# Last-tile tail of the DLRM tower kernel: Gram blocks evacuated in bank pairs, layer-1 output halves shared by two engines, and layer-2 results and bias placed in other PSUM banks

A Trainium2 kernel in raw Bass, reviewed for correctness before it was run.

## The reference

~~~python
import numpy as np
import jax
import jax.numpy as jnp
def _softmax(x, axis=-1):
    return jax.nn.softmax(x, axis=axis)
def _gelu(x):
    return jax.nn.gelu(x, approximate=True)
def _silu(x):
    return jax.nn.silu(x)
def _sigmoid(x):
    return jax.nn.sigmoid(x)
def _layernorm(x, axis=-1, eps=1e-05):
    m = jnp.mean(x, axis=axis, keepdims=True)
    v = jnp.var(x, axis=axis, keepdims=True)
    return (x - m) / jnp.sqrt(v + eps)
def _scatter_add(tgt, idx, src, axis=0):
    return tgt.at[idx].add(src)
def _segment_sum(src, seg, n):
    return jax.ops.segment_sum(src, seg, n)
kernel_name = 'mk_dlrm_tower_d1_rec_r8_3b22b2'
def setup_inputs(seed: int=0):
    np.random.seed(seed)
    _w = jnp.asarray
    def _rec_inputs():
        import jax
        import jax.numpy as jnp
        _tk = jax.random.key(seed)
        dense_ctx = jax.random.normal(jax.random.fold_in(_tk, 190), (2048, 16), jnp.float32)
        ids = jnp.stack([jax.random.randint(jax.random.fold_in(_tk, 200 + f), (2048,), 0, v, jnp.int32) for f, v in enumerate([1000, 12500, 1250, 125000, 12500, 1000, 1000, 12500, 1250, 12500, 1250, 12500, 12500, 12500, 1250, 1000, 12500, 12500, 1000, 1000, 1000, 1000, 1000, 1000, 1000, 1000, 1000])], axis=1)
        tbl_0 = 0.05 * jax.random.normal(jax.random.fold_in(_tk, 500 + 0), (1000, 128), jnp.float32)
        tbl_1 = 0.05 * jax.random.normal(jax.random.fold_in(_tk, 500 + 1), (12500, 128), jnp.float32)
        tbl_2 = 0.05 * jax.random.normal(jax.random.fold_in(_tk, 500 + 2), (1250, 128), jnp.float32)
        tbl_3 = 0.05 * jax.random.normal(jax.random.fold_in(_tk, 500 + 3), (125000, 128), jnp.float32)
        tbl_4 = 0.05 * jax.random.normal(jax.random.fold_in(_tk, 500 + 4), (12500, 128), jnp.float32)
        tbl_5 = 0.05 * jax.random.normal(jax.random.fold_in(_tk, 500 + 5), (1000, 128), jnp.float32)
        tbl_6 = 0.05 * jax.random.normal(jax.random.fold_in(_tk, 500 + 6), (1000, 128), jnp.float32)
        tbl_7 = 0.05 * jax.random.normal(jax.random.fold_in(_tk, 500 + 7), (12500, 128), jnp.float32)
        tbl_8 = 0.05 * jax.random.normal(jax.random.fold_in(_tk, 500 + 8), (1250, 128), jnp.float32)
        tbl_9 = 0.05 * jax.random.normal(jax.random.fold_in(_tk, 500 + 9), (12500, 128), jnp.float32)
        tbl_10 = 0.05 * jax.random.normal(jax.random.fold_in(_tk, 500 + 10), (1250, 128), jnp.float32)
        tbl_11 = 0.05 * jax.random.normal(jax.random.fold_in(_tk, 500 + 11), (12500, 128), jnp.float32)
        tbl_12 = 0.05 * jax.random.normal(jax.random.fold_in(_tk, 500 + 12), (12500, 128), jnp.float32)
        tbl_13 = 0.05 * jax.random.normal(jax.random.fold_in(_tk, 500 + 13), (12500, 128), jnp.float32)
        tbl_14 = 0.05 * jax.random.normal(jax.random.fold_in(_tk, 500 + 14), (1250, 128), jnp.float32)
        tbl_15 = 0.05 * jax.random.normal(jax.random.fold_in(_tk, 500 + 15), (1000, 128), jnp.float32)
        tbl_16 = 0.05 * jax.random.normal(jax.random.fold_in(_tk, 500 + 16), (12500, 128), jnp.float32)
        tbl_17 = 0.05 * jax.random.normal(jax.random.fold_in(_tk, 500 + 17), (12500, 128), jnp.float32)
        tbl_18 = 0.05 * jax.random.normal(jax.random.fold_in(_tk, 500 + 18), (1000, 128), jnp.float32)
        tbl_19 = 0.05 * jax.random.normal(jax.random.fold_in(_tk, 500 + 19), (1000, 128), jnp.float32)
        tbl_20 = 0.05 * jax.random.normal(jax.random.fold_in(_tk, 500 + 20), (1000, 128), jnp.float32)
        tbl_21 = 0.05 * jax.random.normal(jax.random.fold_in(_tk, 500 + 21), (1000, 128), jnp.float32)
        tbl_22 = 0.05 * jax.random.normal(jax.random.fold_in(_tk, 500 + 22), (1000, 128), jnp.float32)
        tbl_23 = 0.05 * jax.random.normal(jax.random.fold_in(_tk, 500 + 23), (1000, 128), jnp.float32)
        tbl_24 = 0.05 * jax.random.normal(jax.random.fold_in(_tk, 500 + 24), (1000, 128), jnp.float32)
        tbl_25 = 0.05 * jax.random.normal(jax.random.fold_in(_tk, 500 + 25), (1000, 128), jnp.float32)
        tbl_26 = 0.05 * jax.random.normal(jax.random.fold_in(_tk, 500 + 26), (1000, 128), jnp.float32)
        _rk = jax.random.fold_in(_tk, 7)
        W_top1 = 0.0161733 * jax.random.normal(jax.random.fold_in(_tk, 801), (3823, 512), jnp.float32)
        W_top2 = 0.0441942 * jax.random.normal(jax.random.fold_in(_tk, 802), (512, 256), jnp.float32)
        W_top3 = 0.0625 * jax.random.normal(jax.random.fold_in(_tk, 803), (256, 1), jnp.float32)
        b_top1 = jnp.zeros((512,), jnp.float32)
        b_top2 = jnp.zeros((256,), jnp.float32)
        return (dense_ctx, ids, tbl_0, tbl_1, tbl_2, tbl_3, tbl_4, tbl_5, tbl_6, tbl_7, tbl_8, tbl_9, tbl_10, tbl_11, tbl_12, tbl_13, tbl_14, tbl_15, tbl_16, tbl_17, tbl_18, tbl_19, tbl_20, tbl_21, tbl_22, tbl_23, tbl_24, tbl_25, tbl_26, W_top1, b_top1, W_top2, b_top2, W_top3)
    dense_ctx, ids, tbl_0, tbl_1, tbl_2, tbl_3, tbl_4, tbl_5, tbl_6, tbl_7, tbl_8, tbl_9, tbl_10, tbl_11, tbl_12, tbl_13, tbl_14, tbl_15, tbl_16, tbl_17, tbl_18, tbl_19, tbl_20, tbl_21, tbl_22, tbl_23, tbl_24, tbl_25, tbl_26, W_top1, b_top1, W_top2, b_top2, W_top3 = _rec_inputs()
    def _L0_rec_setup():
        import jax, jax.numpy as jnp
        import numpy as np
        NUM_FEATURES = 27
        FEATURE_DIM = 128
        BATCH = 2048
        _TRIU_I, _TRIU_J = np.triu_indices(NUM_FEATURES, k=1)
        key = jax.random.key(seed)
        embeddings = jax.random.normal(key, (BATCH, NUM_FEATURES, FEATURE_DIM), dtype=jnp.float32)
        return {'embeddings': embeddings}
    _L0_rec_all = _L0_rec_setup()
    _L0_rec_in = {k: v for k, v in _L0_rec_all.items() if k in ()}
    del _L0_rec_all
    return {'dense_ctx': dense_ctx, 'ids': ids, 'tbl_0': tbl_0, 'tbl_1': tbl_1, 'tbl_2': tbl_2, 'tbl_3': tbl_3, 'tbl_4': tbl_4, 'tbl_5': tbl_5, 'tbl_6': tbl_6, 'tbl_7': tbl_7, 'tbl_8': tbl_8, 'tbl_9': tbl_9, 'tbl_10': tbl_10, 'tbl_11': tbl_11, 'tbl_12': tbl_12, 'tbl_13': tbl_13, 'tbl_14': tbl_14, 'tbl_15': tbl_15, 'tbl_16': tbl_16, 'tbl_17': tbl_17, 'tbl_18': tbl_18, 'tbl_19': tbl_19, 'tbl_20': tbl_20, 'tbl_21': tbl_21, 'tbl_22': tbl_22, 'tbl_23': tbl_23, 'tbl_24': tbl_24, 'tbl_25': tbl_25, 'tbl_26': tbl_26, 'W_top1': W_top1, 'b_top1': b_top1, 'W_top2': W_top2, 'b_top2': b_top2, 'W_top3': W_top3}
def reference(dense_ctx, ids, tbl_0, tbl_1, tbl_2, tbl_3, tbl_4, tbl_5, tbl_6, tbl_7, tbl_8, tbl_9, tbl_10, tbl_11, tbl_12, tbl_13, tbl_14, tbl_15, tbl_16, tbl_17, tbl_18, tbl_19, tbl_20, tbl_21, tbl_22, tbl_23, tbl_24, tbl_25, tbl_26, W_top1, b_top1, W_top2, b_top2, W_top3):
    import jax
    import jax.numpy as jnp
    def _L0_rec_ref(embeddings):
        import jax, jax.numpy as jnp
        import numpy as np
        NUM_FEATURES = 27
        FEATURE_DIM = 128
        BATCH = 2048
        _TRIU_I, _TRIU_J = np.triu_indices(NUM_FEATURES, k=1)
        B = embeddings.shape[0]
        interactions = jnp.einsum('bfd,bgd->bfg', embeddings, embeddings)
        flat_interactions = interactions[:, _TRIU_I, _TRIU_J]
        flat_embeddings = embeddings.reshape(B, -1)
        return jnp.concatenate([flat_embeddings, flat_interactions], axis=1)
    e = jnp.stack([tbl_0[ids[:, 0]], tbl_1[ids[:, 1]], tbl_2[ids[:, 2]], tbl_3[ids[:, 3]], tbl_4[ids[:, 4]], tbl_5[ids[:, 5]], tbl_6[ids[:, 6]], tbl_7[ids[:, 7]], tbl_8[ids[:, 8]], tbl_9[ids[:, 9]], tbl_10[ids[:, 10]], tbl_11[ids[:, 11]], tbl_12[ids[:, 12]], tbl_13[ids[:, 13]], tbl_14[ids[:, 14]], tbl_15[ids[:, 15]], tbl_16[ids[:, 16]], tbl_17[ids[:, 17]], tbl_18[ids[:, 18]], tbl_19[ids[:, 19]], tbl_20[ids[:, 20]], tbl_21[ids[:, 21]], tbl_22[ids[:, 22]], tbl_23[ids[:, 23]], tbl_24[ids[:, 24]], tbl_25[ids[:, 25]], tbl_26[ids[:, 26]]], axis=1)
    z = _L0_rec_ref(e)
    z = z.reshape(z.shape[0], -1)
    h = jnp.concatenate([z, dense_ctx], axis=1)
    h = jnp.maximum(h @ W_top1 + b_top1, 0.0)
    h = jnp.maximum(h @ W_top2 + b_top2, 0.0)
    y = h @ W_top3
    return y
_drawn_inputs = setup_inputs
def setup_inputs(seed=0):
    import zlib
    import numpy as np
    out = dict(_drawn_inputs(seed))
    spreads = {'b_top1': (0.0, 0.1), 'b_top2': (0.0, 0.1)}
    factors = {}
    for name, (base, spread) in spreads.items():
        noise = np.random.default_rng([zlib.crc32(name.encode()), seed]).standard_normal(out[name].shape)
        drawn = base * np.exp(spread * noise) if base else spread * noise
        out[name] = jnp.asarray(drawn.astype(out[name].dtype))
    for name, factor in factors.items():
        out[name] = (out[name] * factor).astype(out[name].dtype)
    return out
~~~

## The kernel before

This version passed the check below.

~~~python
import concourse.bass as bass
from concourse import mybir
from contextlib import ExitStack
def dlrm_tower_kernel(nc, dense_ctx, ids, tables, w_top1, b_top1, w_top2, b_top2, w_top3, out):
    fp32 = mybir.dt.float32
    fp32r = mybir.dt.float32r
    i32 = mybir.dt.int32
    ALU = mybir.AluOpType
    ACT = mybir.ActivationFunctionType
    P = 128
    BATCH, NF = ids.shape
    D = tables[0].shape[1]
    NCTX = dense_ctx.shape[1]
    K1, H1 = w_top1.shape
    H2 = w_top2.shape[1]
    TILES = BATCH // P
    NPAIR = NF * (NF - 1) // 2
    NCOL = NPAIR + NCTX + 1
    assert D == P and K1 == NF * D + NCOL - 1 and H1 == 512 and BATCH % P == 0
    GF = 4
    GROUPS = [list(range(f, min(f + GF, NF))) for f in range(0, NF, GF)]
    NG = len(GROUPS)
    COL_CHUNKS = [(c, min(P, NCOL - c)) for c in range(0, NCOL, P)]
    NCC = len(COL_CHUNKS)
    FULL = NCOL // P
    REST = NCOL - FULL * P
    CHUNK_ENDS = [max(f for f in range(NF) if f * (NF - 1) - f * (f - 1) // 2 < (n + 1) * P)
                  for n in range(FULL)]
    K2 = H1 // P
    PER = H1 // H2
    STAGES = 6
    Q = 32
    NJ = P // Q
    GE = NF + 1
    XW = 2 * GE
    QB = 2
    UNITS = Q // QB
    BANKS = 3
    ctx = ExitStack()
    with ctx:
        def sb(name, shape, dt=fp32):
            return ctx.enter_context(nc.sbuf_tensor(name, shape, dt))
        def ps(name, shape):
            return ctx.enter_context(nc.psum_tensor(name, shape, fp32))
        def sem(name):
            return ctx.enter_context(nc.semaphore(name))
        w_hi = sb("w_hi", [P, NF, H1], fp32r)
        w_lo = sb("w_lo", [P, NF, H1], fp32r)
        w_cols = sb("w_cols", [P, NCC, H1])
        w_2 = sb("w_2", [P, K2, H2])
        emb_x = sb("emb_x", [P, 2, P, Q], fp32r)
        emb = sb("emb", [P, NF * D])
        g_buf = sb("g_buf", [P, 2 * Q * XW])
        gram = sb("gram", [P, NF, NF])
        cols = sb("cols", [P, NCOL])
        ctx_rows = sb("ctx_rows", [P, TILES, NCTX])
        cols_t = sb("cols_t", [P, NCC * P])
        h1 = sb("h1", [P, H1])
        h1_t = sb("h1_t", [P, H1])
        h2 = sb("h2", [P, H2])
        b2_rows = sb("b2_rows", [P, H2])
        w3_rows = sb("w3_rows", [P, H2])
        ident = sb("ident", [P, P])
        idx = sb("idx", [P, TILES, NF], i32)
        idx_first = sb("idx_first", [P, NF], i32)
        y = sb("y", [P, TILES])
        g_raw = g_buf[:, 0:Q * XW].rearrange("p (q n) -> p q n", n=XW)
        g_turned = g_buf[:, Q * XW:2 * Q * XW].rearrange("p (n f) -> p n f", f=Q)
        stage = g_buf[:, 0:STAGES * H1].rearrange("p (s n) -> p s n", s=STAGES)
        ps_t = ps("ps_t", [P, 2, GF * P])
        ps_acc = ps("ps_acc", [P, 2, H1])
        ps_gram = ps("ps_gram", [P, BANKS, 512])
        ps_late = ps("ps_late", [P, 512])
        s_ids = sem("s_ids")
        s_ids_first = sem("s_ids_first")
        s_ctx = sem("s_ctx")
        s_const = sem("s_const")
        s_w_raw = [sem(f"s_w_raw{s}") for s in range(STAGES)]
        s_w_late = sem("s_w_late")
        s_gather = [sem(f"s_gather{g}") for g in range(NG)]
        s_zero = sem("s_zero")
        s_ident = sem("s_ident")
        s_pads = sem("s_pads")
        s_ones = sem("s_ones")
        s_w_hi = sem("s_w_hi")
        s_w_lo = sem("s_w_lo")
        s_pe_t = sem("s_pe_t")
        s_emb_hi = sem("s_emb_hi")
        s_emb_lo = sem("s_emb_lo")
        s_emb_mm = sem("s_emb_mm")
        s_gram = sem("s_gram")
        s_act_raw = sem("s_act_raw")
        s_dve_raw = sem("s_dve_raw")
        s_turned = sem("s_turned")
        s_sum = sem("s_sum")
        s_cols = sem("s_cols")
        s_cols_t = sem("s_cols_t")
        s_cols_out = sem("s_cols_out")
        s_acc = sem("s_acc")
        s_h1 = sem("s_h1")
        s_h1_t = sem("s_h1_t")
        s_h1_out = sem("s_h1_out")
        s_l2 = sem("s_l2")
        s_h2 = sem("s_h2")
        s_y = sem("s_y")
        s_stored = sem("s_stored")
        def emb_part(part, f):
            return emb_x[:, part, :, f]
        def group_part(part, g):
            return emb_x[:, part, :, GROUPS[g][0]:GROUPS[g][-1] + 1]
        def turned_bank(n, g):
            return ps_t[:, n % 2, 0:GF * P].rearrange("p (b f) -> p b f", f=GF)[:, :, 0:len(GROUPS[g])]
        def gram_weights(q):
            return emb_x[:, 0, NJ * q:NJ * (q + 1), :].rearrange("p j f -> p (j f)")
        def gram_stream(q):
            return emb_x[:, :, NJ * q:NJ * (q + 1), 0:GE].rearrange("p x j f -> p j x f")
        def raw_blocks(t, j, k):
            rows = slice(j * Q, (j + 1) * Q)
            bank = (UNITS * t + k) % BANKS
            source = ps_gram[rows, bank, 0:QB * NJ * XW].rearrange("p (q n) -> p q n", q=QB)
            return g_raw[rows, k * QB:(k + 1) * QB, :], source[:, :, j * XW:(j + 1) * XW]
        block = ctx.enter_context(nc.Block())
        @block.sync
        def _(sp):
            def load_weights(c):
                s = c % STAGES
                if c >= STAGES:
                    sp.wait_ge(s_w_lo, c - STAGES + 1)
                sp.dma_start(stage[:, s, :], w_top1[c * P:(c + 1) * P, :]).then_inc(s_w_raw[s], 16)
            sp.dma_start(idx_first[:, :], ids.rearrange("(p t) f -> p t f", t=TILES)[:, 0, :]
                         ).then_inc(s_ids_first, 16)
            for c in range(NF):
                load_weights(c)
                if c == GROUPS[0][-1]:
                    sp.dma_start(idx[:, :, :].rearrange("p t f -> p (t f)"),
                                 ids.rearrange("(p t) f -> p (t f)", t=TILES)).then_inc(s_ids, 16)
            sp.dma_start(w_cols[:, 0:FULL, :], w_top1[NF * D:(NF + FULL) * D, :].rearrange(
                "(c p) n -> p c n", p=P)).then_inc(s_w_late, 16)
            sp.dma_start(w_cols[0:REST - 1, FULL, :], w_top1[(NF + FULL) * D:K1, :]
                         ).then_inc(s_w_late, 16)
            sp.dma_start(w_cols[REST - 1:REST, FULL, :], b_top1.rearrange("(o n) -> o n", o=1)
                         ).then_inc(s_w_late, 16)
            sp.dma_start(w_2[:, :, :], w_top2.rearrange("(k p) n -> p k n", p=P)
                         ).then_inc(s_w_late, 16)
            rows = dense_ctx.rearrange("(q j t) c -> j q (t c)", j=NJ, t=TILES)
            for j in range(NJ):
                sp.dma_start(ctx_rows[j * Q:(j + 1) * Q, :, :].rearrange("p t c -> p (t c)"),
                             rows[j, :, :]).then_inc(s_ctx, 16)
            sp.wait_ge(s_y, TILES)
            sp.dma_start(out.rearrange("(p t) o -> p (t o)", t=TILES),
                         y[:, :]).then_inc(s_stored, 16)
            sp.wait_ge(s_stored, 16)
        @block.gpsimd
        def _(pool):
            pool.memset(ident[:, :], 0.0).then_inc(s_zero, 1)
            pool.wait_ge(s_zero, 1)
            pool.affine_select(out=ident[:, :], in_=ident[:, :], compare_op=ALU.not_equal, fill=1.0,
                               base=0, pattern=[[-1, P]], channel_multiplier=1).then_inc(s_ident, 1)
            pool.wait_ge(s_ids_first, 16)
            for t in range(TILES):
                if t == 1:
                    pool.wait_ge(s_ids, 16)
                for g in range(NG):
                    if t > 0:
                        pool.wait_ge(s_pe_t, NG * (t - 1) + g + 1)
                    for f in GROUPS[g]:
                        rows = idx_first[:, f:f + 1] if t == 0 else idx[:, t, f:f + 1]
                        pool.indirect_dma_start(
                            out=emb[:, f * D:(f + 1) * D], out_offset=None, in_=tables[f],
                            in_offset=bass.IndirectOffsetOnAxis(ap=rows, axis=0)
                        ).then_inc(s_gather[g], 16)
        @block.tensor
        def _(pe):
            def turn_group(t, g):
                n = NG * t + g
                pe.wait_ge(s_gather[g], (t + 1) * 16 * len(GROUPS[g]))
                if n >= 2:
                    pe.wait_ge(s_emb_lo, n - 1)
                for i, f in enumerate(GROUPS[g]):
                    last = pe.transpose(turned_bank(n, g)[:, :, i], emb[:, f * D:(f + 1) * D],
                                        ident[:, :])
                last.then_inc(s_pe_t, 1)
            def multiply(t, f):
                g = f // GF
                if f == 0 and t >= 2:
                    pe.wait_ge(s_h1, t - 1)
                if f == GROUPS[g][0]:
                    pe.wait_ge(s_emb_lo, NG * t + g + 1)
                    if t == 0:
                        pe.wait_ge(s_w_lo, GROUPS[g][-1] + 1)
                acc = ps_acc[:, t % 2, :]
                pe.matmul(acc, emb_part(0, f), w_hi[:, f, :], start=(f == 0), stop=False)
                pe.matmul(acc, emb_part(0, f), w_lo[:, f, :], start=False, stop=False)
                last = pe.matmul(acc, emb_part(1, f), w_hi[:, f, :], start=False, stop=False)
                if f == GROUPS[g][-1]:
                    last.then_inc(s_emb_mm, 1)
            def multiply_group(t, g):
                for f in GROUPS[g]:
                    multiply(t, f)
            def gram_unit(t, k):
                if k == 0:
                    pe.wait_ge(s_emb_lo, NG * t + NG)
                    if t == 0:
                        pe.wait_ge(s_pads, 1)
                n = UNITS * t + k
                if n >= BANKS:
                    m = n - BANKS
                    if m % 2 == 0:
                        pe.wait_ge(s_act_raw, m // 2 + 1)
                    else:
                        pe.wait_ge(s_dve_raw, m // 2 + 1)
                for i in range(QB):
                    q = k * QB + i
                    last = pe.matmul(
                        ps_gram[:, n % BANKS, i * NJ * XW:(i + 1) * NJ * XW],
                        gram_weights(q), gram_stream(q), start=True, stop=True)
                last.then_inc(s_gram, 1)
            def turn_chunk(n, out):
                c, k = COL_CHUNKS[n]
                turned = out[0:k, :].rearrange("p (q j) -> p j q", j=NJ)
                return pe.transpose(turned, cols[:, c:c + k], ident[:, :])
            def multiply_chunk(t, n):
                k = COL_CHUNKS[n][1]
                return pe.matmul(ps_acc[:, t % 2, :], cols_t[0:k, n * P:(n + 1) * P],
                                 w_cols[0:k, n, :], start=False, stop=(n == NCC - 1))
            def turn_columns(t):
                pe.wait_ge(s_cols, t + 1)
                if t > 0:
                    pe.wait_ge(s_h2, t)
                if t == 0:
                    pe.wait_ge(s_ones, 1)
                for n in range(NCC):
                    last = turn_chunk(n, ps_late[:, n * P:(n + 1) * P])
                last.then_inc(s_cols_t, 1)
            def turn_last_chunk(t, n):
                pe.wait_ge(s_cols, t + 1 + n)
                turn_chunk(n, ps_gram[:, n, 0:P]).then_inc(s_cols_t, 1)
            def multiply_columns(t):
                pe.wait_ge(s_cols_out, t + 1)
                if t == 0:
                    pe.wait_ge(s_w_late, 64)
                for n in range(NCC):
                    last = multiply_chunk(t, n)
                last.then_inc(s_acc, 1)
            def multiply_last_chunk(t, n):
                pe.wait_ge(s_cols_out, t + 1 + n)
                last = multiply_chunk(t, n)
                if n == NCC - 1:
                    last.then_inc(s_acc, 1)
            def turn_h1(t):
                pe.wait_ge(s_h1, t + 1)
                for k in range(K2):
                    last = pe.transpose(ps_late[:, k * P:(k + 1) * P], h1[:, k * P:(k + 1) * P],
                                        ident[:, :])
                last.then_inc(s_h1_t, 1)
            def layer_2(t):
                pe.wait_ge(s_h1_out, t + 1)
                for k in range(K2):
                    last = pe.matmul(ps_late[:, 0:H2], h1_t[:, k * P:(k + 1) * P], w_2[:, k, :],
                                     start=(k == 0), stop=(k == K2 - 1))
                last.then_inc(s_l2, 1)
            BEFORE_UNIT = [2, 0, 0, 2, 0, 0, 2, 0, 0, 2, 0, 0, 0, 0, 1, 0]
            assert len(BEFORE_UNIT) == UNITS and sum(BEFORE_UNIT) <= NF - 4 * GF
            pe.wait_ge(s_ident, 1)
            turn_group(0, 0)
            turn_group(0, 1)
            for t in range(TILES - 1):
                multiply_group(t, 0)
                turn_group(t, 2)
                multiply_group(t, 1)
                turn_group(t, 3)
                multiply_group(t, 2)
                if t > 0:
                    turn_columns(t - 1)
                turn_group(t, 4)
                if t > 0:
                    multiply_columns(t - 1)
                multiply_group(t, 3)
                turn_group(t, 5)
                if t > 0:
                    turn_h1(t - 1)
                turn_group(t, 6)
                f = 4 * GF
                for k in range(UNITS):
                    for _ in range(BEFORE_UNIT[k]):
                        multiply(t, f)
                        f += 1
                    gram_unit(t, k)
                    if k in (8, 12):
                        turn_group(t + 1, (k - 8) // 4)
                if t > 0:
                    layer_2(t - 1)
                while f < NF:
                    multiply(t, f)
                    f += 1
            t = TILES - 1
            todo = list(range(NF))
            def multiply_next(count):
                for _ in range(count):
                    multiply(t, todo.pop(0))
            turn_group(t, 2)
            multiply_next(4)
            turn_group(t, 3)
            multiply_next(3)
            turn_group(t, 4)
            multiply_next(2)
            turn_columns(t - 1)
            turn_group(t, 5)
            multiply_columns(t - 1)
            multiply_next(2)
            turn_h1(t - 1)
            turn_group(t, 6)
            layer_2(t - 1)
            for k in range(UNITS):
                if k in (3, 6, 9):
                    multiply_next(2)
                gram_unit(t, k)
            multiply_next(len(todo))
            pe.wait_ge(s_h2, t)
            turn_last_chunk(t, 0)
            turn_last_chunk(t, 1)
            multiply_last_chunk(t, 0)
            multiply_last_chunk(t, 1)
            turn_last_chunk(t, 2)
            multiply_last_chunk(t, 2)
            turn_h1(t)
            layer_2(t)
        @block.scalar
        def _(act):
            def split_weights(c):
                act.wait_ge(s_w_raw[c % STAGES], 16 * (c // STAGES + 1))
                act.activation(w_hi[:, c, :], stage[:, c % STAGES, :],
                               ACT.Copy).then_inc(s_w_hi, 1)
            def split_group(t, g):
                n = NG * t + g
                act.wait_ge(s_pe_t, n + 1)
                if t > 0:
                    act.wait_ge(s_emb_mm, n - NG + 1)
                    act.wait_ge(s_gram, UNITS * t)
                act.activation(group_part(0, g), turned_bank(n, g),
                               ACT.Copy).then_inc(s_emb_hi, 1)
            def take_columns(t):
                act.wait_ge(s_cols_t, t + 1)
                if t > 0:
                    act.wait_ge(s_acc, t)
                act.activation(cols_t[:, 0:FULL * P], ps_late[:, 0:FULL * P], ACT.Copy)
                act.activation(cols_t[0:REST, FULL * P:NCC * P], ps_late[0:REST, FULL * P:NCC * P],
                               ACT.Copy).then_inc(s_cols_out, 1)
            def take_last_columns(t):
                act.wait_ge(s_acc, t)
                for n, (c, k) in enumerate(COL_CHUNKS):
                    act.wait_ge(s_cols_t, t + 1 + n)
                    act.activation(cols_t[0:k, n * P:(n + 1) * P], ps_gram[0:k, n, 0:P],
                                   ACT.Copy).then_inc(s_cols_out, 1)
            def relu_h1(t):
                act.wait_ge(s_acc, t + 1)
                if t > 0:
                    act.wait_ge(s_h1_t, t)
                act.activation(h1[:, :], ps_acc[:, t % 2, :], ACT.Relu).then_inc(s_h1, 1)
            def take_h1(t):
                act.wait_ge(s_h1_t, t + 1)
                if t > 0:
                    act.wait_ge(s_l2, t)
                act.activation(h1_t[:, :], ps_late[:, :], ACT.Copy).then_inc(s_h1_out, 1)
            def take_blocks(t, k):
                act.wait_ge(s_gram, UNITS * t + k + 1)
                if k == 0:
                    if t == 0:
                        act.wait_ge(s_w_lo, NF)
                    else:
                        act.wait_ge(s_turned, t)
                for j in range(NJ):
                    target, source = raw_blocks(t, j, k)
                    last = act.activation(target, source, ACT.Copy)
                last.then_inc(s_act_raw, 1)
            act.dma_start(b2_rows[:, :], b_top2.partition_broadcast(P)).then_inc(s_const, 16)
            act.dma_start(w3_rows[:, :],
                          w_top3.rearrange("k o -> (k o)").partition_broadcast(P)
                          ).then_inc(s_const, 16)
            for t in range(TILES - 1):
                for g in range(NG):
                    if t == 0:
                        for c in GROUPS[g]:
                            split_weights(c)
                    split_group(t, g)
                    if t > 0 and g == 3:
                        take_columns(t - 1)
                    if t > 0 and g == 4:
                        relu_h1(t - 1)
                    if t > 0 and g == 5:
                        take_h1(t - 1)
                for k in range(0, UNITS, 2):
                    take_blocks(t, k)
            t = TILES - 1
            for g in range(5):
                split_group(t, g)
            take_columns(t - 1)
            split_group(t, 5)
            relu_h1(t - 1)
            split_group(t, 6)
            take_h1(t - 1)
            for k in range(0, UNITS, 2):
                take_blocks(t, k)
            take_last_columns(t)
            relu_h1(t)
            take_h1(t)
        @block.vector
        def _(dve):
            def split_weights(c):
                dve.wait_ge(s_w_hi, c + 1)
                dve.tensor_tensor(w_lo[:, c, :], stage[:, c % STAGES, :],
                                  w_hi[:, c, :].bitcast(fp32),
                                  ALU.subtract).then_inc(s_w_lo, 1)
            def split_group(t, g):
                n = NG * t + g
                dve.wait_ge(s_emb_hi, n + 1)
                dve.tensor_tensor(group_part(1, g), turned_bank(n, g),
                                  group_part(0, g).bitcast(fp32),
                                  ALU.subtract).then_inc(s_emb_lo, 1)
            def take_blocks(t, k):
                dve.wait_ge(s_gram, UNITS * t + k + 1)
                if t == 0 and k == 1:
                    dve.wait_ge(s_w_lo, NF)
                for j in range(NJ):
                    target, source = raw_blocks(t, j, k)
                    last = dve.tensor_copy(target, source)
                last.then_inc(s_dve_raw, 1)
            def turn_blocks(t):
                dve.wait_ge(s_act_raw, UNITS // 2 * (t + 1))
                dve.wait_ge(s_dve_raw, UNITS // 2 * (t + 1))
                dve.transpose(g_turned.rearrange("p n f -> p (n f)"),
                              g_raw.rearrange("p q n -> p n q")).then_inc(s_turned, 1)
            def add_parts(t):
                dve.wait_ge(s_turned, t + 1)
                dve.tensor_tensor(gram[:, :, :], g_turned[:, 0:NF, 0:NF],
                                  g_turned[:, GE:GE + NF, 0:NF], ALU.add).then_inc(s_sum, 1)
            def pack_pairs(t, f_from, f_to):
                if f_from == 0:
                    dve.wait_ge(s_sum, t + 1)
                    if t == 0:
                        dve.wait_ge(s_ctx, 16 * NJ)
                    else:
                        dve.wait_ge(s_cols_t, t)
                    dve.tensor_copy(cols[:, NPAIR:NPAIR + NCTX], ctx_rows[:, t, :])
                for f in range(f_from, f_to):
                    c = f * (NF - 1) - f * (f - 1) // 2
                    last = dve.tensor_tensor(cols[:, c:c + NF - 1 - f], gram[:, f + 1:NF, f],
                                             g_turned[:, GE + f, f + 1:NF], ALU.add)
                    if f == NF - 2 or t == TILES - 1 and f in CHUNK_ENDS:
                        last.then_inc(s_cols, 1)
            def layer_3(t):
                if t == 0:
                    dve.wait_ge(s_const, 32)
                dve.wait_ge(s_l2, t + 1)
                dve.tensor_tensor(h2[:, :], ps_late[:, 0:H2], b2_rows[:, :],
                                  ALU.add).then_inc(s_h2, 1)
                dve.wait_ge(s_h2, t + 1)
                dve.scalar_tensor_tensor(out=h2[:, :], in0=h2[:, :], scalar=0.0,
                                         in1=w3_rows[:, :], op0=ALU.max, op1=ALU.mult,
                                         accum_out=y[:, t:t + 1]).then_inc(s_y, 1)
            dve.memset(emb_x[:, :, :, NF:Q].bitcast(fp32), 0.0).then_inc(s_pads, 1)
            dve.memset(cols[:, NCOL - 1:NCOL], 1.0).then_inc(s_ones, 1)
            for t in range(TILES - 1):
                for g in range(NG):
                    if t == 0:
                        for c in GROUPS[g]:
                            split_weights(c)
                    split_group(t, g)
                    if t > 0:
                        if g == 0:
                            turn_blocks(t - 1)
                        if g == 1:
                            add_parts(t - 1)
                            pack_pairs(t - 1, 0, 10)
                        if g == 2:
                            pack_pairs(t - 1, 10, NF - 1)
                            if t > 1:
                                layer_3(t - 2)
                for k in range(1, UNITS, 2):
                    take_blocks(t, k)
            t = TILES - 1
            split_group(t, 0)
            split_group(t, 1)
            turn_blocks(t - 1)
            split_group(t, 2)
            layer_3(t - 2)
            add_parts(t - 1)
            split_group(t, 3)
            pack_pairs(t - 1, 0, NF - 1)
            split_group(t, 4)
            split_group(t, 5)
            split_group(t, 6)
            layer_3(t - 1)
            for k in range(1, UNITS, 2):
                take_blocks(t, k)
            turn_blocks(t)
            add_parts(t)
            pack_pairs(t, 0, NF - 1)
            layer_3(t)
N_TABLES = 27
_INS = (["dense_ctx", "ids"] + [f"tbl_{i}" for i in range(N_TABLES)]
        + ["W_top1", "b_top1", "W_top2", "b_top2", "W_top3"])
def kernel(**inputs):
    import numpy as np
    import concourse.bacc as bacc
    from concourse.bass_utils import run_bass_kernel_spmd
    nc = bacc.Bacc("TRN2", target_bir_lowering=False, num_devices=1)
    arrays, aps = {}, {}
    for name in _INS:
        a = np.ascontiguousarray(inputs[name])
        arrays[f"in_{name}"] = a
        aps[name] = nc.dram_tensor(f"in_{name}", a.shape, mybir.dt.from_np(a.dtype),
                                   kind="ExternalInput").ap()
    batch = inputs["ids"].shape[0]
    out = nc.dram_tensor("out", (batch, 1), mybir.dt.float32, kind="ExternalOutput").ap()
    dlrm_tower_kernel(nc, aps["dense_ctx"], aps["ids"], [aps[f"tbl_{i}"] for i in range(N_TABLES)],
                      aps["W_top1"], aps["b_top1"], aps["W_top2"], aps["b_top2"], aps["W_top3"], out)
    r = run_bass_kernel_spmd(nc, [arrays], core_ids=[0])
    return r.results[0]["out"]
~~~

## The change

The change shortens the serial tail after the last batch tile. `ps_late` becomes the fourth bank of `ps_gram`, so the last tile can produce Gram blocks two banks at a time over three rotating pairs (`pair_banks`), halving the number of evacuation instructions. The ReLU and the transposed copy of `h1` are divided between the Scalar and Vector engines. The layer-2 bias is preloaded into PSUM by a rank-one matmul, and the previous tile's layer 2 goes aside into its own free accumulator bank.

~~~diff
--- before.py
+++ after.py
@@ -35,8 +35,10 @@
     XW = 2 * GE
     QB = 2
     UNITS = Q // QB
     BANKS = 3
+    PAIRS = UNITS // 2
+    HALF = H1 // 2
     ctx = ExitStack()
     with ctx:
         def sb(name, shape, dt=fp32):
             return ctx.enter_context(nc.sbuf_tensor(name, shape, dt))
@@ -63,15 +65,16 @@
         ident = sb("ident", [P, P])
         idx = sb("idx", [P, TILES, NF], i32)
         idx_first = sb("idx_first", [P, NF], i32)
         y = sb("y", [P, TILES])
+        ones = sb("ones", [1, P])
         g_raw = g_buf[:, 0:Q * XW].rearrange("p (q n) -> p q n", n=XW)
         g_turned = g_buf[:, Q * XW:2 * Q * XW].rearrange("p (n f) -> p n f", f=Q)
         stage = g_buf[:, 0:STAGES * H1].rearrange("p (s n) -> p s n", s=STAGES)
         ps_t = ps("ps_t", [P, 2, GF * P])
         ps_acc = ps("ps_acc", [P, 2, H1])
-        ps_gram = ps("ps_gram", [P, BANKS, 512])
-        ps_late = ps("ps_late", [P, 512])
+        ps_gram = ps("ps_gram", [P, BANKS + 1, 512])
+        ps_late = ps_gram[:, BANKS, :]
         s_ids = sem("s_ids")
         s_ids_first = sem("s_ids_first")
         s_ctx = sem("s_ctx")
         s_const = sem("s_const")
@@ -99,8 +102,10 @@
         s_acc = sem("s_acc")
         s_h1 = sem("s_h1")
         s_h1_t = sem("s_h1_t")
         s_h1_out = sem("s_h1_out")
+        s_h1_right = sem("s_h1_right")
+        s_h1_right_out = sem("s_h1_right_out")
         s_l2 = sem("s_l2")
         s_h2 = sem("s_h2")
         s_y = sem("s_y")
         s_stored = sem("s_stored")
@@ -118,8 +123,16 @@
             rows = slice(j * Q, (j + 1) * Q)
             bank = (UNITS * t + k) % BANKS
             source = ps_gram[rows, bank, 0:QB * NJ * XW].rearrange("p (q n) -> p q n", q=QB)
             return g_raw[rows, k * QB:(k + 1) * QB, :], source[:, :, j * XW:(j + 1) * XW]
+        def pair_banks(p):
+            return (ps_gram[:, 0:2, :], ps_gram[:, 2:4, :], ps_t[:, :, :])[p % 3]
+        def raw_pair(p, j):
+            rows = slice(j * Q, (j + 1) * Q)
+            target = g_raw[rows, p * 2 * QB:(p + 1) * 2 * QB, :].rearrange(
+                "p (b q) n -> p b q n", b=2)
+            source = pair_banks(p)[rows, :, 0:QB * NJ * XW].rearrange("p b (q n) -> p b q n", q=QB)
+            return target, source[:, :, :, j * XW:(j + 1) * XW]
         block = ctx.enter_context(nc.Block())
         @block.sync
         def _(sp):
             def load_weights(c):
@@ -214,8 +227,27 @@
                     last = pe.matmul(
                         ps_gram[:, n % BANKS, i * NJ * XW:(i + 1) * NJ * XW],
                         gram_weights(q), gram_stream(q), start=True, stop=True)
                 last.then_inc(s_gram, 1)
+            def gram_pair(t, p):
+                if p == 0:
+                    pe.wait_ge(s_emb_lo, NG * t + NG)
+                    pe.wait_ge(s_act_raw, UNITS // 2 * t)
+                    pe.wait_ge(s_dve_raw, UNITS // 2 * t)
+                if p == 1:
+                    pe.wait_ge(s_h1_out, t)
+                if p >= 3:
+                    m = p - 3
+                    if m % 2 == 0:
+                        pe.wait_ge(s_act_raw, UNITS // 2 * t + m // 2 + 1)
+                    else:
+                        pe.wait_ge(s_dve_raw, UNITS // 2 * t + m // 2 + 1)
+                for i in range(2 * QB):
+                    q = p * 2 * QB + i
+                    c = i % QB * NJ * XW
+                    last = pe.matmul(pair_banks(p)[:, i // QB, c:c + NJ * XW], gram_weights(q),
+                                     gram_stream(q), start=True, stop=True)
+                last.then_inc(s_gram, 1)
             def turn_chunk(n, out):
                 c, k = COL_CHUNKS[n]
                 turned = out[0:k, :].rearrange("p (q j) -> p j q", j=NJ)
                 return pe.transpose(turned, cols[:, c:c + k], ident[:, :])
@@ -227,9 +259,9 @@
                 pe.wait_ge(s_cols, t + 1)
                 if t > 0:
                     pe.wait_ge(s_h2, t)
                 if t == 0:
-                    pe.wait_ge(s_ones, 1)
+                    pe.wait_ge(s_ones, 2)
                 for n in range(NCC):
                     last = turn_chunk(n, ps_late[:, n * P:(n + 1) * P])
                 last.then_inc(s_cols_t, 1)
             def turn_last_chunk(t, n):
@@ -258,8 +290,37 @@
                 for k in range(K2):
                     last = pe.matmul(ps_late[:, 0:H2], h1_t[:, k * P:(k + 1) * P], w_2[:, k, :],
                                      start=(k == 0), stop=(k == K2 - 1))
                 last.then_inc(s_l2, 1)
+            def layer_2_aside(t):
+                pe.wait_ge(s_h1_out, t + 1)
+                for k in range(K2):
+                    last = pe.matmul(ps_acc[:, t % 2, 0:H2], h1_t[:, k * P:(k + 1) * P],
+                                     w_2[:, k, :], start=(k == 0), stop=(k == K2 - 1))
+                last.then_inc(s_l2, 1)
+            def turn_last_h1(t):
+                pe.wait_ge(s_h1, t + 1)
+                for k in range(K2 // 2):
+                    last = pe.transpose(ps_late[:, k * P:(k + 1) * P], h1[:, k * P:(k + 1) * P],
+                                        ident[:, :])
+                last.then_inc(s_h1_t, 1)
+                pe.wait_ge(s_h1_right, 1)
+                for k in range(K2 // 2, K2):
+                    last = pe.transpose(ps_t[:, 0, k * P - HALF:(k + 1) * P - HALF],
+                                        h1[:, k * P:(k + 1) * P], ident[:, :])
+                last.then_inc(s_h1_t, 1)
+            def last_bias():
+                pe.wait_ge(s_const, 32)
+                pe.matmul(ps_t[:, 1, 0:H2], ones[:, :], b2_rows[0:1, :], start=True, stop=False)
+            def last_layer_2(t):
+                for k in range(K2):
+                    if k == 0:
+                        pe.wait_ge(s_h1_out, t + 1)
+                    if k == K2 // 2:
+                        pe.wait_ge(s_h1_right_out, 1)
+                    last = pe.matmul(ps_t[:, 1, 0:H2], h1_t[:, k * P:(k + 1) * P], w_2[:, k, :],
+                                     start=False, stop=(k == K2 - 1))
+                last.then_inc(s_l2, 1)
             BEFORE_UNIT = [2, 0, 0, 2, 0, 0, 2, 0, 0, 2, 0, 0, 0, 0, 1, 0]
             assert len(BEFORE_UNIT) == UNITS and sum(BEFORE_UNIT) <= NF - 4 * GF
             pe.wait_ge(s_ident, 1)
             turn_group(0, 0)
@@ -300,32 +361,34 @@
                     multiply(t, todo.pop(0))
             turn_group(t, 2)
             multiply_next(4)
             turn_group(t, 3)
-            multiply_next(3)
+            multiply_next(6)
             turn_group(t, 4)
             multiply_next(2)
             turn_columns(t - 1)
+            multiply_next(2)
+            multiply_columns(t - 1)
             turn_group(t, 5)
-            multiply_columns(t - 1)
             multiply_next(2)
             turn_h1(t - 1)
             turn_group(t, 6)
-            layer_2(t - 1)
-            for k in range(UNITS):
-                if k in (3, 6, 9):
-                    multiply_next(2)
-                gram_unit(t, k)
+            multiply_next(2)
+            for p in range(PAIRS):
+                gram_pair(t, p)
+                if p in (2, 5):
+                    multiply_next(1)
             multiply_next(len(todo))
-            pe.wait_ge(s_h2, t)
+            layer_2_aside(t - 1)
             turn_last_chunk(t, 0)
+            multiply_last_chunk(t, 0)
             turn_last_chunk(t, 1)
-            multiply_last_chunk(t, 0)
+            turn_last_chunk(t, 2)
             multiply_last_chunk(t, 1)
-            turn_last_chunk(t, 2)
             multiply_last_chunk(t, 2)
-            turn_h1(t)
-            layer_2(t)
+            last_bias()
+            turn_last_h1(t)
+            last_layer_2(t)
         @block.scalar
         def _(act):
             def split_weights(c):
                 act.wait_ge(s_w_raw[c % STAGES], 16 * (c // STAGES + 1))
@@ -372,8 +435,24 @@
                 for j in range(NJ):
                     target, source = raw_blocks(t, j, k)
                     last = act.activation(target, source, ACT.Copy)
                 last.then_inc(s_act_raw, 1)
+            def take_pair(t, p):
+                act.wait_ge(s_gram, UNITS * t + p + 1)
+                if p == 0:
+                    act.wait_ge(s_turned, t)
+                for j in range(NJ):
+                    target, source = raw_pair(p, j)
+                    last = act.activation(target, source, ACT.Copy)
+                last.then_inc(s_act_raw, 1)
+            def relu_left_h1(t):
+                act.wait_ge(s_acc, t + 1)
+                act.wait_ge(s_h1_t, t)
+                act.activation(h1[:, 0:HALF], ps_acc[:, t % 2, 0:HALF], ACT.Relu).then_inc(s_h1, 1)
+            def take_left_h1(t):
+                act.wait_ge(s_h1_t, t + 1)
+                act.wait_ge(s_l2, t)
+                act.activation(h1_t[:, 0:HALF], ps_late[:, 0:HALF], ACT.Copy).then_inc(s_h1_out, 1)
             act.dma_start(b2_rows[:, :], b_top2.partition_broadcast(P)).then_inc(s_const, 16)
             act.dma_start(w3_rows[:, :],
                           w_top3.rearrange("k o -> (k o)").partition_broadcast(P)
                           ).then_inc(s_const, 16)
@@ -394,17 +473,17 @@
             t = TILES - 1
             for g in range(5):
                 split_group(t, g)
             take_columns(t - 1)
+            relu_h1(t - 1)
             split_group(t, 5)
-            relu_h1(t - 1)
             split_group(t, 6)
             take_h1(t - 1)
-            for k in range(0, UNITS, 2):
-                take_blocks(t, k)
+            for p in range(0, PAIRS, 2):
+                take_pair(t, p)
             take_last_columns(t)
-            relu_h1(t)
-            take_h1(t)
+            relu_left_h1(t)
+            take_left_h1(t)
         @block.vector
         def _(dve):
             def split_weights(c):
                 dve.wait_ge(s_w_hi, c + 1)
@@ -424,11 +503,18 @@
                 for j in range(NJ):
                     target, source = raw_blocks(t, j, k)
                     last = dve.tensor_copy(target, source)
                 last.then_inc(s_dve_raw, 1)
+            def take_pair(t, p):
+                dve.wait_ge(s_gram, UNITS * t + p + 1)
+                for j in range(NJ):
+                    target, source = raw_pair(p, j)
+                    last = dve.tensor_copy(target, source)
+                last.then_inc(s_dve_raw, 1)
             def turn_blocks(t):
-                dve.wait_ge(s_act_raw, UNITS // 2 * (t + 1))
-                dve.wait_ge(s_dve_raw, UNITS // 2 * (t + 1))
+                takes = UNITS // 2 if t < TILES - 1 else PAIRS // 2
+                dve.wait_ge(s_act_raw, UNITS // 2 * t + takes)
+                dve.wait_ge(s_dve_raw, UNITS // 2 * t + takes)
                 dve.transpose(g_turned.rearrange("p n f -> p (n f)"),
                               g_raw.rearrange("p q n -> p n q")).then_inc(s_turned, 1)
             def add_parts(t):
                 dve.wait_ge(s_turned, t + 1)
@@ -451,16 +537,31 @@
             def layer_3(t):
                 if t == 0:
                     dve.wait_ge(s_const, 32)
                 dve.wait_ge(s_l2, t + 1)
-                dve.tensor_tensor(h2[:, :], ps_late[:, 0:H2], b2_rows[:, :],
+                result = ps_acc[:, t % 2, 0:H2] if t == TILES - 2 else ps_late[:, 0:H2]
+                dve.tensor_tensor(h2[:, :], result, b2_rows[:, :],
                                   ALU.add).then_inc(s_h2, 1)
                 dve.wait_ge(s_h2, t + 1)
                 dve.scalar_tensor_tensor(out=h2[:, :], in0=h2[:, :], scalar=0.0,
                                          in1=w3_rows[:, :], op0=ALU.max, op1=ALU.mult,
                                          accum_out=y[:, t:t + 1]).then_inc(s_y, 1)
+            def relu_right_h1(t):
+                dve.wait_ge(s_acc, t + 1)
+                dve.wait_ge(s_h1_t, t)
+                dve.tensor_scalar(h1[:, HALF:H1], ps_acc[:, t % 2, HALF:H1], 0.0, None,
+                                  op0=ALU.max).then_inc(s_h1_right, 1)
+            def take_right_h1(t):
+                dve.wait_ge(s_h1_t, t + 2)
+                dve.tensor_copy(h1_t[:, HALF:H1], ps_t[:, 0, 0:HALF]).then_inc(s_h1_right_out, 1)
+            def last_layer_3(t):
+                dve.wait_ge(s_l2, t + 1)
+                dve.scalar_tensor_tensor(out=h2[:, :], in0=ps_t[:, 1, 0:H2], scalar=0.0,
+                                         in1=w3_rows[:, :], op0=ALU.max, op1=ALU.mult,
+                                         accum_out=y[:, t:t + 1]).then_inc(s_y, 1)
             dve.memset(emb_x[:, :, :, NF:Q].bitcast(fp32), 0.0).then_inc(s_pads, 1)
             dve.memset(cols[:, NCOL - 1:NCOL], 1.0).then_inc(s_ones, 1)
+            dve.memset(ones[:, :], 1.0).then_inc(s_ones, 1)
             for t in range(TILES - 1):
                 for g in range(NG):
                     if t == 0:
                         for c in GROUPS[g]:
@@ -489,15 +590,17 @@
             pack_pairs(t - 1, 0, NF - 1)
             split_group(t, 4)
             split_group(t, 5)
             split_group(t, 6)
-            layer_3(t - 1)
-            for k in range(1, UNITS, 2):
-                take_blocks(t, k)
+            for p in range(1, PAIRS, 2):
+                take_pair(t, p)
             turn_blocks(t)
             add_parts(t)
             pack_pairs(t, 0, NF - 1)
-            layer_3(t)
+            layer_3(t - 1)
+            relu_right_h1(t)
+            take_right_h1(t)
+            last_layer_3(t)
 N_TABLES = 27
 _INS = (["dense_ctx", "ids"] + [f"tbl_{i}" for i in range(N_TABLES)]
         + ["W_top1", "b_top1", "W_top2", "b_top2", "W_top3"])
 def kernel(**inputs):
~~~

## The check

The check is the build for the chip, then a run in the instruction-level simulator with its race detector on. The run must end, and the outputs must be finite and agree with the reference within bounds. The ways it can end:

A. it passes
B. a data race: two accesses to the same memory (SBUF, PSUM or DRAM) that nothing orders, a PSUM bank conflict among them
C. a semaphore race: a wait that different increments can meet, or an increment or clear that is not ordered with a wait and can change what the wait sees
D. deadlock or hang: instructions wait on each other for ever, whether the build finds the cycle, the simulator stops, or the run times out
E. NaN or inf turns up in an output or on the way
F. wrong values: finite, but they differ from the reference by more than the check allows
G. a read of memory that was never written or still holds another tile's data, or an access out of bounds
H. the build refuses the kernel: no space, an operand or instruction that the hardware rules do not allow, or a check of the builder such as low-precision accumulation
I. the chip stops the program with an error

## The review, before the run

Constants: TILES=16, NG=7, UNITS=16, PAIRS=8, NCOL=368. Most of the new code runs for t=15; the `ps_late` alias and `layer_3(14)` are among the exceptions.

**Space.** PSUM is 2+2+4 = 8 banks. `ones` adds 512 bytes to about 198,300 bytes per partition, below the roughly 208 KiB that is usable. Safe.

**Gram pairs, counts.** Tile 15 starts with `s_gram`=240 and `s_act_raw`=`s_dve_raw`=120. Pairs 0,2,4,6 go to ACT and 1,3,5,7 to DVE, so each counter ends at 124. `turn_blocks(15)` waits for 8·15+4 = 124. Safe.

**Gram pairs, reuse.** Pair p overwrites the banks of p-3.
- p=3 waits ACT 121, p=4 DVE 121, p=5 ACT 122, p=6 DVE 122, p=7 ACT 123. Each is the correct reader.
- Bank 3 was last read by `take_h1(14)`, which `pe.wait_ge(s_h1_out, t)` covers at p=1.
- `ps_t` was last read by split group 6, which `s_emb_lo` ≥ 112 covers.

**Layout.** Matmul i writes bank i//2 at column (i%2)·224, and `raw_pair` maps (b q) to p·4+2b+q. This matches `g_raw`. All columns read (0–447) have been written.

**PE order.** The `multiply_next` counts sum to 4+6+2+2+2+2+1+1+7 = 27. The early f=8 needs `s_emb_lo` ≥ 108, which comes from group 2, already transposed. `turn_columns(14)`, `take_columns`, `multiply_columns`, `relu_h1(14)`, `turn_h1(14)` and group 6 form no cycle.

**`layer_2_aside(14)`.** It writes `ps_acc` bank 0 after PE has waited for `s_h1` ≥ 15, while tile 15 accumulates in bank 1. `layer_3(14)` reads the same bank 0 after `s_l2` ≥ 15. Safe.

**Last column chunks.** `turn_last_chunk` reuses banks 0–2. Readers of pairs 6 and 7 are ordered through `turn_blocks(15)` and then `s_cols`. `s_cols_t` and `s_cols_out` reach 16, 17, 18 as waited for.

**Bias and layer 2.** `last_bias` opens `ps_t` bank 1 with `start=True`. The right-half transposes touch bank 0 only, so the written-bits of bank 1 survive. `ones` is covered by `s_ones` ≥ 2 at the first `turn_columns`, and `b2_rows` by `s_const` ≥ 32. Bias before ReLU is the right arithmetic.

**h1 and h1_t halves.** `s_h1_t` goes 15, 16, 17, and the readers wait for 16 (ACT) and 17 (DVE). The old `h1` is released by `s_h1_t` ≥ 15. The old `h1_t` is released by `s_l2` ≥ 15, directly on ACT and through `layer_3(14)` on DVE. `s_y` ends at 16. Safe.

**Least trusted place: `relu_left_h1` against `relu_right_h1`.** Both wait only for `s_acc` ≥ 16 and `s_h1_t` ≥ 15.
- ACT reads `ps_acc[:, t % 2, 0:HALF]` while DVE reads `ps_acc[:, t % 2, HALF:H1]`.
- H1=512 fp32 is 2048 bytes, so both halves lie in `ps_acc` bank 1, on all 128 partitions.
- DVE finishes `layer_3(14)` while PE still waits for the last column copies and runs two 512-column fp32 matmuls. Both engines are therefore probably parked on the same increment and start together.
- No semaphore runs from one to the other: `s_h1` and `s_h1_right` are both consumed by PE alone.

The Trainium skill's PSUM page says two engines on one bank and quadrant collide even at disjoint columns, and even when both only read. The other two-engine hand-overs avoid this. `split_group` on DVE follows `s_emb_hi`, ACT and DVE take different bank pairs, and the `h1` transposes go to `ps_late` and `ps_t` bank 0. A detector that applies the bank rule to reads will object here. One that looks only at overlapping bytes or at TensorE writes will not.

**Build rules.** `raw_pair` needs three free dimensions, and the K=1 fp32 matmul and `tensor_scalar` with one operation look legal.

Chances: A 0.32, B 0.59, C 0.01, D 0.02, E 0.01, F 0.01, G 0.01, H 0.02, I 0.01.

Forecast: B

## The result

The version failed with a data race.

~~~text
PsumBankConflict: PSUM bank conflict (core 0): DVE READ(ps_acc) and the earlier Activation READ(ps_acc) both use PSUM bank 3, partitions 0-31, and nothing orders them: the earlier instruction is Activation instruction #701 and engine DVE is only synchronized with Activation instructions through #700. Two engines may not access one 2048-byte PSUM bank within the same 32-partition quadrant at the same time, reads included and whether or not their bytes overlap (here partitions 0-127 on Activation and 0-127 on DVE): the bank is one single-ported RAM per partition and the hardware does not arbitrate. On trn2 the NEFF runs to completion and NRT reports TRAINIUM_NC_ERROR_TYPE_PSUM_COLLISION (NRT_EXEC_COMPLETED_WITH_ERR, code 1004), a colliding read can return corrupted data and a colliding Activation or DVE write is mostly dropped; measured for every pairing of a PE write, an Activation read or write and a DVE read or write in one block, clean across quadrants and across banks. Order the two with a semaphore wait, or put them on different banks. (neuron-cc's scheduler fences such pairs, in a pass concourse does not run; Tile serializes the accesses to each PSUM bank.)
Prior Instruction I-5979 : ACT Activation wait:S[s_h1_t]>=15 out=[dt.float32@h1_set:[[512, 128], [1, 256]]] in=[dt.float32@ps_acc_set+512:[[1024, 128], [1, 256]], 0, 1, 0] func=ActivationFunctionType.Relu  update:S[s_h1]++1
Current Instruction I-7494 : DVE TensorScalarPtr wait:S[s_h1_t]>=15 out=[dt.float32@h1_set+256:[[512, 128], [1, 256]]] in=[dt.float32@ps_acc_set+768:[[1024, 128], [1, 256]], 0] op0=AluOpType.max reverse0=False op1=AluOpType.bypass reverse1=False apply_transpose=False is_tensor_scalar_addr=False is_scalar_tensor_tensor=False is_tensor_tensor_scan=False negate_second_output=False  update:S[s_h1_right]++1
~~~

## The repair

A later version passed the same check. Against the failing version:

~~~diff
--- before.py
+++ after.py
@@ -103,7 +103,6 @@
         s_h1 = sem("s_h1")
         s_h1_t = sem("s_h1_t")
         s_h1_out = sem("s_h1_out")
-        s_h1_right = sem("s_h1_right")
         s_h1_right_out = sem("s_h1_right_out")
         s_l2 = sem("s_l2")
         s_h2 = sem("s_h2")
@@ -303,7 +302,6 @@
                     last = pe.transpose(ps_late[:, k * P:(k + 1) * P], h1[:, k * P:(k + 1) * P],
                                         ident[:, :])
                 last.then_inc(s_h1_t, 1)
-                pe.wait_ge(s_h1_right, 1)
                 for k in range(K2 // 2, K2):
                     last = pe.transpose(ps_t[:, 0, k * P - HALF:(k + 1) * P - HALF],
                                         h1[:, k * P:(k + 1) * P], ident[:, :])
@@ -444,10 +442,6 @@
                     target, source = raw_pair(p, j)
                     last = act.activation(target, source, ACT.Copy)
                 last.then_inc(s_act_raw, 1)
-            def relu_left_h1(t):
-                act.wait_ge(s_acc, t + 1)
-                act.wait_ge(s_h1_t, t)
-                act.activation(h1[:, 0:HALF], ps_acc[:, t % 2, 0:HALF], ACT.Relu).then_inc(s_h1, 1)
             def take_left_h1(t):
                 act.wait_ge(s_h1_t, t + 1)
                 act.wait_ge(s_l2, t)
@@ -481,7 +475,7 @@
             for p in range(0, PAIRS, 2):
                 take_pair(t, p)
             take_last_columns(t)
-            relu_left_h1(t)
+            relu_h1(t)
             take_left_h1(t)
         @block.vector
         def _(dve):
@@ -545,11 +539,6 @@
                 dve.scalar_tensor_tensor(out=h2[:, :], in0=h2[:, :], scalar=0.0,
                                          in1=w3_rows[:, :], op0=ALU.max, op1=ALU.mult,
                                          accum_out=y[:, t:t + 1]).then_inc(s_y, 1)
-            def relu_right_h1(t):
-                dve.wait_ge(s_acc, t + 1)
-                dve.wait_ge(s_h1_t, t)
-                dve.tensor_scalar(h1[:, HALF:H1], ps_acc[:, t % 2, HALF:H1], 0.0, None,
-                                  op0=ALU.max).then_inc(s_h1_right, 1)
             def take_right_h1(t):
                 dve.wait_ge(s_h1_t, t + 2)
                 dve.tensor_copy(h1_t[:, HALF:H1], ps_t[:, 0, 0:HALF]).then_inc(s_h1_right_out, 1)
@@ -597,7 +586,6 @@
             add_parts(t)
             pack_pairs(t, 0, NF - 1)
             layer_3(t - 1)
-            relu_right_h1(t)
             take_right_h1(t)
             last_layer_3(t)
 N_TABLES = 27
~~~

## Which parts matter

Each of these was run through the same check:

- only the part of the repair at lines 306 to 306 (from `pe.wait_ge(s_h1_right, 1)`) of the failing version: failed with a data race, as before
- only the part of the repair at lines 484 to 484 (from `relu_left_h1(t)`) of the failing version: failed with a data race, as before
- only the part of the repair at lines 600 to 600 (from `relu_right_h1(t)`) of the failing version: deadlocked ("DeadlockException: Deadlock detected! / simulate(): machine quiescent with 27 timeline(s) still parked — deadlock: /   core 0 I-111: parked on SemWait { wait: SyncWait { sync_type: semaphore, id: 144, ant_name: Some("s_y"), wait_mode: sem_ge_imm, wait_value: Some(16), wait_reg: None }, receive_overhead_ns: 0 }")
- the repair without its part at lines 106 to 106 (from `s_h1_right = sem("s_h1_right")`) of the failing version: passed the check
- the repair without its part at lines 447 to 450 (from `def relu_left_h1(t):`) of the failing version: passed the check

## Why

**The fault.** The change shares the last tile's layer-1 ReLU between two engines. ACT executes `act.activation(h1[:, 0:HALF], ps_acc[:, t % 2, 0:HALF], ACT.Relu).then_inc(s_h1, 1)`. DVE executes `dve.tensor_scalar(h1[:, HALF:H1], ps_acc[:, t % 2, HALF:H1], 0.0, None,`.

The columns do not overlap, but the bank is the same. `H1` is 512, so one slot of `ps_acc` is 512 × 4 = 2048 bytes, exactly one PSUM bank. At `t = TILES - 1 = 15`, `t % 2` is 1. The message agrees: ACT reads from `ps_acc_set+512` and DVE from `ps_acc_set+768`, 256 elements each, in PSUM bank 3. That bank follows the two banks of `ps_t` and the first of `ps_acc`.

**The missing order.** Both functions wait for `s_acc` at `t + 1` = 16 and for `s_h1_t` at 15, and for nothing else. The increment that brings `s_acc` to 16 comes from PE, after its last column chunk, so the same event can release both engines. The two results, `s_h1` and `s_h1_right`, are awaited by PE alone. Neither engine learns, before its own read, whether the other has finished.

The message says that DVE is synchronized with Activation through #700, while the ReLU is #701. This fits the code. PE waits for `s_cols_out` 18, set by ACT's last column copy, before it increments `s_acc`. DVE therefore inherits ACT's progress up to that copy and no further.

**The repair.** Three lines change what the machine executes.
- Line 484, `relu_left_h1(t)`, becomes `relu_h1(t)`. ACT now applies the ReLU to all 512 columns.
- Line 600, the call `relu_right_h1(t)`, goes. DVE no longer reads that bank.
- Line 306, `pe.wait_ge(s_h1_right, 1)`, goes, because nothing increments that semaphore any more. PE's `pe.wait_ge(s_h1, t + 1)` now covers both halves of `h1`.

This cures the fault, because the second reader of the bank is gone. The price is that the ReLU is no longer shared. How much time that costs is not shown.

**What the runs of parts decide.** With line 306 alone removed, both reads remain, and the race came as before. With line 484 alone changed, DVE still reads the bank that ACT reads, and the race came as before.

With line 600 alone removed, the run deadlocked. In PE's code, `turn_last_h1` first transposes the left half, then waits for `s_h1_right`, and only then transposes the right half. The one increment of `s_h1_right` stood in DVE's program at the removed call, ahead of `take_right_h1`. So PE waits for an increment that is no longer in any program. DVE waits in `take_right_h1` for `s_h1_t` 17, which PE would set after that wait, and SP stays at `s_y` 16. The tool names only the `s_y` wait; the rest of the chain is read from the code.

Removing the declaration of `s_h1_right` or the definition of `relu_left_h1` is not needed for the cure: the repair passed with each of them left in, in separate runs. The definition of `relu_right_h1` emits nothing once it is uncalled, though leaving it in was not run.

**Not settled.** The three executing lines without the other parts were not run together. Keeping both halves, with DVE waiting for `s_h1` at 16 before its read, would also order the two reads; that is not run. The Gram pairs, the bias matmul, `layer_2_aside` and the split copy of `h1_t` stay in the passing version.

## On a chip

It can do harm on a chip. The Trainium skill's PSUM page reports that a ScalarE read and a VectorE read overlapping in time on one bank and quadrant raise `PSUM_COLLISION`, disjoint columns included, and that colliding readers mostly get wrong data; the tool message names the same error and says that a colliding read can return corrupted data. Whether these two reads overlap in time on hardware was not run, but both wait for the same `s_acc` increment.

## The review in hindsight

The review was right in letter and in place. The deciding step was to turn the halves into bytes, "H1=512 fp32 is 2048 bytes, so both halves lie in `ps_acc` bank 1, on all 128 partitions", and then to look for a semaphore between the readers: "No semaphore runs from one to the other: `s_h1` and `s_h1_right` are both consumed by PE alone."

Bank 1 of `ps_acc` there is PSUM bank 3 of the message. The remark that both engines are probably parked on the same increment agrees with the waits in the code.

The 0.32 left on a pass came from doubt about whether the detector applies the bank rule to reads, not from any ordering found in the code. Its clearances of the pair rotation, the bias and the aside layer 2 are consistent with the repaired version, which keeps those parts and passed.

## What to carry to other kernels

When work on one PSUM tile is divided between ScalarE and VectorE, convert the halves to bytes and banks: disjoint columns of one 2 KiB bank still conflict within the same 32-partition quadrant, even when both engines only read. Look for an order that runs from one engine's access to the other's, directly or through a third engine, because a wait that both share can release them together and orders nothing between them. When one half of such a split is taken out, take out the wait on its increment as well, give the other engine the whole range, and check that the remaining wait covers that range for every reader; here, removing the call alone turned the race into a deadlock.
